# A change to a kernel

A Trainium2 kernel in Tile for eight cores. Each change is traced through the code before it is run; then its result is given, and at the end why.

## The inputs

From the reference program:

~~~python
kernel_name = 'mk_flamingo_gated_d1_seqx_r4_7792cc'
~~~

The reference program's inputs, by name, type and shape, before any split over the cores:

~~~text
x: bfloat16 [16, 128, 1024]
ctx_4096: bfloat16 [16, 128, 1024]
g_xattn: bfloat16 [1]
g_ffn: bfloat16 [1]
L0_xattn_Wq: bfloat16 [1024, 1024]
L0_xattn_Wk: bfloat16 [1024, 256]
L0_xattn_Wv: bfloat16 [1024, 256]
L0_xattn_Wo: bfloat16 [1024, 1024]
L0_ffn_W_gate: bfloat16 [2752, 1024]
L0_ffn_W_up: bfloat16 [2752, 1024]
L0_ffn_W_down: bfloat16 [1024, 2752]
~~~

## The kernel

This version passes the check below.

~~~python
from concourse import bass, mybir
from concourse.libnrt import (
    PhysicalAddress,
    get_dma_mask_from_physical,
    logical_to_physical_core_id,
)
BF = mybir.dt.bfloat16
F32 = mybir.dt.float32
AF = mybir.ActivationFunctionType
ALU = mybir.AluOpType
AX = mybir.AxisListType
ET = mybir.EngineType
GROUPS = [list(range(8))]
ALL8 = ("core_a", "core_b", "hbm")
PIECES = [768, 768, 640, 576]
PIECE_P = [128, 128, 128, 96]
N_ARMS = 512
EPS = 1e-5
def input_shard_spec():
    return {
        "x": (ALL8, None, None),
        "ctx_4096": (ALL8, None, None),
        "L0_ffn_W_gate": (None, ALL8),
        "L0_ffn_W_up": (None, ALL8),
        "L0_ffn_W_down": (ALL8, None),
    }
def kernel(tc, ins, outs):
    nc = tc.nc
    x, ctx = ins["x"], ins["ctx_4096"]
    wq, wk, wv, wo = (ins["L0_xattn_W" + c] for c in "qkvo")
    wg, wu, wd = (ins["L0_ffn_W_" + c] for c in ("gate", "up", "down"))
    out = outs[0]
    with (
        tc.sbuf_pool(name="big", bufs=1) as big,
        tc.sbuf_pool(name="small", bufs=1) as small,
        tc.sbuf_pool(name="rot", bufs=2) as rot,
    ):
        body(tc, nc, big, small, rot, x, ctx, wq, wk, wv, wo, wg, wu, wd,
             ins["g_xattn"], ins["g_ffn"], out)
def body(tc, nc, big, small, rot, x, ctx, wq, wk, wv, wo, wg, wu, wd, g1, g2, out):
    pe, dve, act, pool, sp = nc.tensor, nc.vector, nc.scalar, nc.gpsimd, nc.sync
    def at(shape, off, name, dt=BF):
        return big.tile(shape, dt, name=name, offset=off)
    OW = [0, 24576, 49152, 69632]
    ctx_s = at([128, 2, 1024], 69632, "ctx_s")
    ctxT = at([128, 8, 256], 73728, "ctxT")
    xn = at([128, 2, 1024], 77824, "xn")
    xnT = at([128, 8, 256], 81920, "xnT")
    wk_s = at([128, 8, 256], 88064, "wk_s")
    wv_s = at([128, 8, 256], 92160, "wv_s")
    wq_r = at([128, 8, 1024], 49152, "wq_r")
    wq_s = at([128, 8, 2, 4, 4, 32], 96256, "wq_s")
    wo_s = at([128, 8, 1024], 112640, "wo_s")
    on = 135168
    ngu = []
    for i, w in enumerate(PIECES):
        r = w // PIECE_P[i]
        ngu.append(at([PIECE_P[i], 2, r, 128], on, f"ngu{i}"))
        on += 2 * r * 256
    nd = at([128, 2752], 146944, "nd")
    os_ = 152448
    sgu = []
    for i, w in enumerate(PIECES):
        sgu.append(at([128, 2, w], os_, f"sgu{i}"))
        os_ += 4 * w
    sd = [at([128, 11, 128], 163456 + i * 2816, f"sd{i}") for i in range(2)]
    x_s = at([128, 2, 1024], 169088, "x_s")
    qT = at([128, 2, 2, 4, 128], 173184, "qT")
    kT = at([128, 2, 256], 177280, "kT")
    V = at([128, 2, 8, 34], 178304, "V")
    x1 = at([128, 2, 1024], 187648, "x1", F32)
    gb = small.tile([128, 2], BF, name="gb")
    act.dma_start(out=gb[:, 0:1], in_=g1[None, :].to_broadcast([128, 1]))
    act.dma_start(out=gb[:, 1:2], in_=g2[None, :].to_broadcast([128, 1]))
    for b in range(2):
        sp.dma_start(out=ctx_s[:, b, :], in_=ctx[b])
        act.dma_start(out=x_s[:, b, :], in_=x[b])
    sp.dma_start(out=wk_s[:], in_=wk[:, :].rearrange("(k p) n -> p k n", p=128))
    sp.dma_start(out=wv_s[:], in_=wv[:, :].rearrange("(k p) n -> p k n", p=128))
    wqv = wq[:, :].rearrange("(k p) n -> p k n", p=128)
    for i in range(2):
        sp.dma_start(out=wq_r[:, :, i * 512:(i + 1) * 512], in_=wqv[:, :, i * 512:(i + 1) * 512])
    f0 = 0
    for i, w in enumerate(PIECES):
        for j, src in enumerate((wg, wu)):
            sp.dma_start(
                out=ngu[i][:, j, :, :],
                in_=src[f0:f0 + w, :].rearrange("(p r) d -> p r d", p=PIECE_P[i]),
            )
        f0 += w
    sp.dma_start(out=wo_s[:], in_=wo[:, :].rearrange("(k p) n -> p k n", p=128))
    sp.dma_start(out=nd[:], in_=wd[:, :])
    ident = small.tile([128, 128], BF, name="ident")
    pool.memset(ident[:], 0.0)
    pool.affine_select(out=ident[:], in_=ident[:], compare_op=ALU.not_equal, fill=1.0,
                       base=0, pattern=[[-1, 128]], channel_multiplier=1)
    sel = small.tile([128, 4, 128], BF, name="sel")
    dve.memset(sel[:], 0.0)
    for g in range(4):
        dve.tensor_copy(
            out=sel[:, g, :].rearrange("p (a c) -> p a c", a=1),
            in_=ident[:, g:g + 1].rearrange("p (a c) -> p a c", a=1).to_broadcast([128, 1, 128]),
        )
        for h in range(1, 4):
            dve.tensor_tensor(
                out=sel[:, g, :], in0=sel[:, g, :],
                in1=ident[:, 32 * h + g:32 * h + g + 1].to_broadcast([128, 128]), op=ALU.add)
    eps = small.tile([128, 1], F32, name="eps")
    dve.memset(eps[:], EPS)
    dve.memset(V[:, :, :, 32:33], 1.0)
    tg = small.tile([128, 2], F32, name="tg")
    act.activation(out=tg[:], in_=gb[:], func=AF.Tanh)
    act.preload_act_table_set("natural_log_exp_and_others")
    mbuf = [small.tile([128, 4, 32], BF, name=f"mbuf{u}") for u in range(4)]
    for u in range(4):
        pool.memset(mbuf[u][:], 0.0)
    def norm(src, dst, b, tag):
        st = rot.tile([128, 2, 6], F32, name="st" + tag)
        for i in range(2):
            dve.bn_stats(out=st[:, i, :], in_=src[:, b, i * 512:(i + 1) * 512])
        mv = rot.tile([128, 2], F32, name="mv" + tag)
        dve.bn_aggr(out=mv[:], in_=st[:].rearrange("p a c -> p (a c)"))
        rs = rot.tile([128, 1], F32, name="rs" + tag)
        act.activation(out=rs[:], in_=mv[:, 1:2], func=AF.Ln, bias=eps[:])
        act.activation(out=rs[:], in_=rs[:], func=AF.Exp, scale=-0.5)
        dve.tensor_scalar(out=dst[:, b, :], in0=src[:, b, :], scalar1=mv[:, 0:1],
                          scalar2=rs[:], op0=ALU.subtract, op1=ALU.mult)
    with tc.psum_pool(name="pp", bufs=4) as pp:
        def pt(shape, dt=F32):
            return pp.tile(shape, dt, name="p")
        def transposed(src, dst, b, copy):
            t = pt([128, 8, 128], BF)
            for k in range(8):
                pe.transpose(t[:, k, :], src[:, b, k * 128:(k + 1) * 128], ident[:])
            copy(out=dst[:, :, b * 128:(b + 1) * 128], in_=t[:])
        for b in range(2):
            transposed(ctx_s, ctxT, b, act.copy)
        for b in range(2):
            norm(x_s, xn, b, "a")
        for hq in range(2):
            t = pt([128, 256])
            for k in range(8):
                pe.matmul(t[:], lhsT=wk_s[:, k, hq * 128:(hq + 1) * 128], rhs=ctxT[:, k, :],
                          start=k == 0, stop=k == 7)
            act.copy(out=kT[:, hq, :], in_=t[:])
        for b in range(2):
            t = pt([128, 256])
            for k in range(8):
                pe.matmul(t[:], lhsT=ctxT[:, k, b * 128:(b + 1) * 128], rhs=wv_s[:, k, :],
                          start=k == 0, stop=k == 7)
            act.copy(out=V[:, b, :, 0:32], in_=t[:].rearrange("p (h d) -> p h d", d=32))
        for b in range(2):
            transposed(xn, xnT, b, dve.tensor_copy)
        for hq in range(2):
            src = wq_r[:, :, hq * 512:(hq + 1) * 512].rearrange(
                "p k (h g d) -> p k h g d", h=4, g=4)
            for g in range(4):
                (dve if g < 3 else pool).tensor_copy(
                    out=wq_s[:, :, hq, g, :, :], in_=src[:, :, :, g, :])
        for hq in range(2):
            for g2_ in range(2):
                t = pt([128, 2, 256])
                for gi in range(2):
                    g = g2_ * 2 + gi
                    for k in range(8):
                        w = wq_s[:, k, hq, g, :, :]
                        pe.matmul(t[:, gi, :], lhsT=w.rearrange("p h d -> p (h d)"), rhs=xnT[:, k, :], start=k == 0, stop=k == 7)
                for b in range(2):
                    (act.copy if b else dve.tensor_copy)(
                        out=qT[:, hq, b, g2_ * 2:g2_ * 2 + 2, :], in_=t[:, :, b * 128:(b + 1) * 128])
        WGU = []
        WD = []
        def spread_gu(i):
            w, P = PIECES[i], PIECE_P[i]
            r = w // P
            for j in range(2):
                t = pt([128, r, P], BF)
                for q in range(r):
                    pe.transpose(t[:, q, :], ngu[i][:, j, q, :], ident[:P, :P])
                o = sgu[i][:, j, :].rearrange("d (p r) -> d r p", r=r)
                (act.copy if j else dve.tensor_copy)(out=o, in_=t[:])
            d = at([128, 8, 2, w], OW[i], f"WGU{i}")
            WGU.append(d)
            dv = d[:].rearrange("p r j w -> p r (j w)")
            with tc.collective(replica_groups=GROUPS, shared_outs=[dv], sems=1) as cc:
                inc = cc.remote_dma_broadcast_einops(
                    dv, sgu[i][:].rearrange("p j w -> p (j w)"),
                    remote_sem=cc.sems[0], repeat="R p c -> S p R c")
                cc.wait_inc(cc.sems[0], inc, acquire=[dv])
        def spread_d(i):
            for lo, n in ((0, 6), (6, 5)):
                t = pt([128, n, 128], BF)
                for q in range(n):
                    j = i * 11 + lo + q
                    c = j * 128 if j < 21 else 2624
                    pe.transpose(t[:, q, :], nd[:, c:c + 128], ident[:])
                (dve.tensor_copy if lo else act.copy)(out=sd[i][:, lo:lo + n, :], in_=t[:])
        def send_d(i):
            d = at([128, 8, 11, 128], (88064, 112640)[i], f"WD{i}")
            WD.append(d)
            dv = d[:].rearrange("p r j w -> p r (j w)")
            with tc.collective(replica_groups=GROUPS, shared_outs=[dv], sems=1) as cc:
                inc = cc.remote_dma_broadcast_einops(
                    dv, sd[i][:].rearrange("p j w -> p (j w)"),
                    remote_sem=cc.sems[0], repeat="R p c -> S p R c")
                cc.wait_inc(cc.sems[0], inc, acquire=[dv])
        for i in range(4):
            spread_gu(i)
        for i in range(2):
            spread_d(i)
        attn = at([128, 2, 1024], 135168, "attn")
        attnT = at([128, 8, 256], 139264, "attnT")
        x2n = at([128, 2, 1024], 143360, "x2n")
        x2nT = at([128, 8, 256], 147456, "x2nT")
        with tc.psum_pool(name="ps", bufs=1) as ps:
            for b in range(2):
                for hq in range(2):
                    u = b * 2 + hq
                    s = ps.tile([128, 4, 512], F32, name="s")
                    for g in range(4):
                        for h in range(4):
                            pr = slice(32 * h, 32 * h + 32)
                            pe.matmul(s[:, h, g * 128:(g + 1) * 128], lhsT=qT[pr, hq, b, g, :],
                                      rhs=kT[pr, hq, b * 128:(b + 1) * 128],
                                      start=True, stop=True, tile_position=(32 * h, 0))
                    dve.tensor_reduce(out=mbuf[u][:, :, 0:4],
                                      in_=s[:].rearrange("p h (g k) -> p h g k", g=4),
                                      axis=AX.X, op=ALU.max, negate=True)
                    mt = pt([128, 128], BF)
                    pe.transpose(mt[:], mbuf[u][:].rearrange("p a c -> p (a c)"), ident[:])
                    mT = rot.tile([128, 128], BF, name="mT")
                    act.copy(out=mT[:], in_=mt[:])
                    st_ = ps.tile([128, 4, 512], F32, name="s")
                    for h in range(4):
                        pr = slice(32 * h, 32 * h + 32)
                        pe.matmul(st_[:, h, :], lhsT=kT[pr, hq, b * 128:(b + 1) * 128],
                                  rhs=qT[pr, hq, b, :, :].rearrange("p g q -> p (g q)"),
                                  start=True, stop=False, tile_position=(32 * h, 0))
                    for g in range(4):
                        for h in range(4):
                            pr = slice(32 * h, 32 * h + 32)
                            pe.matmul(st_[:, h, g * 128:(g + 1) * 128], lhsT=sel[pr, g, :],
                                      rhs=mT[pr, :], start=False, stop=g == 3,
                                      tile_position=(32 * h, 0))
                    P = at([128, 4, 4, 128], 179392 + 4096 * (u % 2), f"P{u}")
                    act.activation(out=P[:].rearrange("p h g q -> p h (g q)"), in_=st_[:],
                                   func=AF.Exp, scale=32.0 ** -0.5)
                    for hh in range(2):
                        o = pt([128, 8, 33])
                        for e in range(8):
                            h, g = hh * 2 + e // 4, e % 4
                            pe.matmul(o[:, e, :], lhsT=P[:, h, g, :], rhs=V[:, b, hq * 4 + h, 0:33],
                                      start=True, stop=True)
                        rc = rot.tile([128, 8], F32, name="rc")
                        dve.reciprocal(out=rc[:], in_=o[:, :, 32])
                        c0 = hq * 512 + hh * 256
                        dve.tensor_tensor(
                            out=attn[:, b, c0:c0 + 256].rearrange("p (e d) -> p e d", d=32),
                            in0=o[:, :, 0:32], in1=rc[:].unsqueeze(2).to_broadcast([128, 8, 32]),
                            op=ALU.mult)
                transposed(attn, attnT, b, act.copy)
                for hf in range(2):
                    t = pt([128, 512])
                    for k in range(8):
                        pe.matmul(t[:], lhsT=attnT[:, k, b * 128:(b + 1) * 128],
                                  rhs=wo_s[:, k, hf * 512:(hf + 1) * 512], start=k == 0, stop=k == 7)
                    sl = slice(hf * 512, (hf + 1) * 512)
                    dve.scalar_tensor_tensor(out=x1[:, b, sl], in0=t[:], scalar=tg[:, 0:1],
                                             in1=x_s[:, b, sl], op0=ALU.mult, op1=ALU.add)
                norm(x1, x2n, b, "b")
                transposed(x2n, x2nT, b, dve.tensor_copy)
        for i in range(2):
            send_d(i)
        act.preload_act_table(AF.Silu)
        hT = at([128, 22, 256], 173184, "hT")
        WH = small.tile([128, 8, 128], BF, name="WH")
        for gu in range(2):
            pool.tensor_copy(out=WH[:, :, gu * 64:(gu + 1) * 64], in_=WGU[3][:, :, gu, 512:576])
        pool.memset(hT[0:64, 21, :], 0.0)
        for i in range(4):
            for q in range(PIECES[i] // 128):
                j = 6 * i + q if i < 3 else 17 + q
                t = pt([128, 2, 256])
                for gu in range(2):
                    for k in range(8):
                        pe.matmul(t[:, gu, :], lhsT=WGU[i][:, k, gu, q * 128:(q + 1) * 128],
                                  rhs=x2nT[:, k, :], start=k == 0, stop=k == 7)
                gs = rot.tile([128, 256], BF, name="gs", bufs=3)
                act.activation(out=gs[:], in_=t[:, 0, :], func=AF.Silu)
                dve.tensor_tensor(out=hT[:, j, :], in0=gs[:], in1=t[:, 1, :], op=ALU.mult)
        t = pt([128, 256])
        for k in range(8):
            pe.matmul(t[:], lhsT=WH[:, k, :], rhs=x2nT[:, k, :], start=k == 0, stop=k == 7)
        gs = rot.tile([128, 256], BF, name="gs", bufs=3)
        act.activation(out=gs[64:128, :], in_=t[0:64, :], func=AF.Silu)
        dve.tensor_tensor(out=hT[64:128, 21, :], in0=gs[64:128, :], in1=t[64:128, :], op=ALU.mult)
        outv = out[:, :, :].rearrange("(r b) p d -> b p r d", b=2)
        rv = [at([128, 8, 512], 8192 * pc, f"rv{pc}") for pc in range(4)]
        with (
            tc.psum_pool(name="pd", bufs=4) as pd,
            tc.collective(replica_groups=GROUPS, shared_outs=[r[:] for r in rv], sems=4) as cc,
        ):
            for b in range(2):
                for hf in range(2):
                    pc = b * 2 + hf
                    t = pd.tile([128, 512], F32, name="y")
                    for j in range(22):
                        pe.matmul(t[:], lhsT=hT[:, j, b * 128:(b + 1) * 128],
                                  rhs=WD[j // 11][:, 4 * hf:4 * hf + 4, j % 11, :],
                                  start=j == 0, stop=j == 21)
                    y = at([128, 512], 169088 + 1024 * pc, f"y{pc}")
                    dve.scalar_tensor_tensor(out=y[:], in0=t[:], scalar=tg[:, 1:2],
                                             in1=x1[:, b, hf * 512:(hf + 1) * 512],
                                             op0=ALU.mult, op1=ALU.add)
                    gather(tc, nc, cc, cc.sems[pc], y, rv[pc], outv[b][:, :, hf * 512:(hf + 1) * 512])
def gather(tc, nc, cc, sem, y, rv, ov):
    for arm in tc.SwitchCoreId([ET.Pool, ET.SP], n=N_ARMS):
        rank = arm.logical % 8
        me = int(arm) % 128
        to = logical_to_physical_core_id(arm.logical - rank, arm.node_id_4, trn_type="TRN2")
        if rank == 0:
            cc.wait_entry_barrier(synchronizes=[rv[:]])
            nc.sync.dma_start(out=ov[:, 0, :], in_=y[:])
            cc.wait_inc(sem, 7 * 4, acquire=[rv[:]])
            nc.sync.dma_start(out=ov[:, 1:8, :], in_=rv[:, 1:8, :])
        else:
            mask = get_dma_mask_from_physical(me, to)
            lanes = [e for e in range(16) if mask >> e & 1][:4]
            pa = PhysicalAddress.from_phys(to)
            cc.remote_dma(rv[:, rank, :], y[:], remote_sem=sem, pid=pa.pnc, routing_id=pa.rid,
                          dma_engine_mask=sum(1 << e for e in lanes))
~~~

## The check

Each version is built for the chip and then run in the instruction-level simulator with its race detector on. The run must end, and the outputs must be finite and agree with the reference within bounds. A version can fail by a data race, a semaphore race, a deadlock, NaN or inf, wrong values, a read of memory that it has not written, or a refusal by the build. The simulator fills memory that was never written with NaN and refuses most reads of bytes that still belong to an earlier tile. Tile gives a tile its slot at its first write; tiles of one tag take their slots in the order in which the code first writes them, while other ready work may be reordered; a deadlock over slots is found when the kernel is built.

## Change 1, to the kernel above

~~~diff
--- before.py
+++ after.py
@@ -16,6 +16,7 @@
 PIECE_P = [128, 128, 128, 96]
 N_ARMS = 512
 EPS = 1e-5
+LAST = [(0, 0, 512), (0, 512, 512), (1, 0, 512), (1, 512, 256), (1, 768, 256)]
 def input_shard_spec():
     return {
         "x": (ALL8, None, None),
@@ -69,51 +70,47 @@
     kT = at([128, 2, 256], 177280, "kT")
     V = at([128, 2, 8, 34], 178304, "V")
     x1 = at([128, 2, 1024], 187648, "x1", F32)
+    act.preload_act_table_set("natural_log_exp_and_others")
     gb = small.tile([128, 2], BF, name="gb")
     act.dma_start(out=gb[:, 0:1], in_=g1[None, :].to_broadcast([128, 1]))
     act.dma_start(out=gb[:, 1:2], in_=g2[None, :].to_broadcast([128, 1]))
     for b in range(2):
         sp.dma_start(out=ctx_s[:, b, :], in_=ctx[b])
-        act.dma_start(out=x_s[:, b, :], in_=x[b])
     sp.dma_start(out=wk_s[:], in_=wk[:, :].rearrange("(k p) n -> p k n", p=128))
+    for b in range(2):
+        sp.dma_start(out=x_s[:, b, :], in_=x[b])
     sp.dma_start(out=wv_s[:], in_=wv[:, :].rearrange("(k p) n -> p k n", p=128))
     wqv = wq[:, :].rearrange("(k p) n -> p k n", p=128)
     for i in range(2):
         sp.dma_start(out=wq_r[:, :, i * 512:(i + 1) * 512], in_=wqv[:, :, i * 512:(i + 1) * 512])
-    f0 = 0
-    for i, w in enumerate(PIECES):
+    def load_share(i):
+        f0, w = sum(PIECES[:i]), PIECES[i]
         for j, src in enumerate((wg, wu)):
             sp.dma_start(
                 out=ngu[i][:, j, :, :],
                 in_=src[f0:f0 + w, :].rearrange("(p r) d -> p r d", p=PIECE_P[i]),
             )
-        f0 += w
+    load_share(0)
+    load_share(1)
     sp.dma_start(out=wo_s[:], in_=wo[:, :].rearrange("(k p) n -> p k n", p=128))
+    load_share(2)
+    load_share(3)
     sp.dma_start(out=nd[:], in_=wd[:, :])
     ident = small.tile([128, 128], BF, name="ident")
     pool.memset(ident[:], 0.0)
     pool.affine_select(out=ident[:], in_=ident[:], compare_op=ALU.not_equal, fill=1.0,
                        base=0, pattern=[[-1, 128]], channel_multiplier=1)
     sel = small.tile([128, 4, 128], BF, name="sel")
-    dve.memset(sel[:], 0.0)
-    for g in range(4):
-        dve.tensor_copy(
-            out=sel[:, g, :].rearrange("p (a c) -> p a c", a=1),
-            in_=ident[:, g:g + 1].rearrange("p (a c) -> p a c", a=1).to_broadcast([128, 1, 128]),
-        )
-        for h in range(1, 4):
-            dve.tensor_tensor(
-                out=sel[:, g, :], in0=sel[:, g, :],
-                in1=ident[:, 32 * h + g:32 * h + g + 1].to_broadcast([128, 128]), op=ALU.add)
+    sel1 = small.tile([128, 4], F32, name="sel1")
+    dve.tensor_reduce(out=sel1[:], in_=ident[:].rearrange("p (h r) -> p r h", h=4)[:, 0:4, :],
+                      axis=AX.X, op=ALU.add)
+    dve.tensor_copy(out=sel[:], in_=sel1[:].unsqueeze(2).to_broadcast([128, 4, 128]))
     eps = small.tile([128, 1], F32, name="eps")
     dve.memset(eps[:], EPS)
     dve.memset(V[:, :, :, 32:33], 1.0)
-    tg = small.tile([128, 2], F32, name="tg")
-    act.activation(out=tg[:], in_=gb[:], func=AF.Tanh)
-    act.preload_act_table_set("natural_log_exp_and_others")
-    mbuf = [small.tile([128, 4, 32], BF, name=f"mbuf{u}") for u in range(4)]
-    for u in range(4):
-        pool.memset(mbuf[u][:], 0.0)
+    mbuf = [small.tile([128, 4, 32], BF, name=f"mbuf{u}") for u in range(8)]
+    for u in range(8):
+        (pool if u > 1 else dve).memset(mbuf[u][:], 0.0)
     def norm(src, dst, b, tag):
         st = rot.tile([128, 2, 6], F32, name="st" + tag)
         for i in range(2):
@@ -125,18 +122,23 @@
         act.activation(out=rs[:], in_=rs[:], func=AF.Exp, scale=-0.5)
         dve.tensor_scalar(out=dst[:, b, :], in0=src[:, b, :], scalar1=mv[:, 0:1],
                           scalar2=rs[:], op0=ALU.subtract, op1=ALU.mult)
+    def transposed(pl, src, dst, b, copy):
+        t = pl.tile([128, 8, 128], BF, name="p")
+        for k in range(8):
+            pe.transpose(t[:, k, :], src[:, b, k * 128:(k + 1) * 128], ident[:])
+        copy(out=dst[:, :, b * 128:(b + 1) * 128], in_=t[:])
+    attn = at([128, 2, 1024], 135168, "attn")
+    attnT = at([128, 8, 256], 139264, "attnT")
+    x2n = at([128, 2, 1024], 143360, "x2n")
+    x2nT = at([128, 8, 256], 147456, "x2nT")
+    tg = small.tile([128, 2], F32, name="tg")
+    WGU = [at([128, 8, 2, w], OW[i], f"WGU{i}") for i, w in enumerate(PIECES)]
+    WD = [at([128, 8, 11, 128], (88064, 112640)[i], f"WD{i}") for i in range(2)]
     with tc.psum_pool(name="pp", bufs=4) as pp:
         def pt(shape, dt=F32):
             return pp.tile(shape, dt, name="p")
-        def transposed(src, dst, b, copy):
-            t = pt([128, 8, 128], BF)
-            for k in range(8):
-                pe.transpose(t[:, k, :], src[:, b, k * 128:(k + 1) * 128], ident[:])
-            copy(out=dst[:, :, b * 128:(b + 1) * 128], in_=t[:])
-        for b in range(2):
-            transposed(ctx_s, ctxT, b, act.copy)
-        for b in range(2):
-            norm(x_s, xn, b, "a")
+        for b in range(2):
+            transposed(pp, ctx_s, ctxT, b, act.copy)
         for hq in range(2):
             t = pt([128, 256])
             for k in range(8):
@@ -144,32 +146,38 @@
                           start=k == 0, stop=k == 7)
             act.copy(out=kT[:, hq, :], in_=t[:])
         for b in range(2):
+            norm(x_s, xn, b, "a")
+        for b in range(2):
             t = pt([128, 256])
             for k in range(8):
                 pe.matmul(t[:], lhsT=ctxT[:, k, b * 128:(b + 1) * 128], rhs=wv_s[:, k, :],
                           start=k == 0, stop=k == 7)
             act.copy(out=V[:, b, :, 0:32], in_=t[:].rearrange("p (h d) -> p h d", d=32))
         for b in range(2):
-            transposed(xn, xnT, b, dve.tensor_copy)
-        for hq in range(2):
+            transposed(pp, xn, xnT, b, dve.tensor_copy)
+        gf = small.tile([128, 2], F32, name="gf")
+        dve.tensor_scalar(out=gf[:], in0=gb[:], scalar1=20.0, scalar2=-20.0, op0=ALU.min, op1=ALU.max)
+        act.activation(out=gf[:], in_=gf[:], func=AF.Exp, scale=2.0)
+        dve.tensor_scalar(out=gf[:], in0=gf[:], scalar1=1.0, scalar2=None, op0=ALU.add)
+        dve.reciprocal(out=gf[:], in_=gf[:])
+        dve.tensor_scalar(out=tg[:], in0=gf[:], scalar1=-2.0, scalar2=1.0, op0=ALU.mult, op1=ALU.add)
+        def q_proj(hq):
             src = wq_r[:, :, hq * 512:(hq + 1) * 512].rearrange(
                 "p k (h g d) -> p k h g d", h=4, g=4)
             for g in range(4):
                 (dve if g < 3 else pool).tensor_copy(
                     out=wq_s[:, :, hq, g, :, :], in_=src[:, :, :, g, :])
-        for hq in range(2):
             for g2_ in range(2):
                 t = pt([128, 2, 256])
                 for gi in range(2):
                     g = g2_ * 2 + gi
                     for k in range(8):
-                        w = wq_s[:, k, hq, g, :, :]
-                        pe.matmul(t[:, gi, :], lhsT=w.rearrange("p h d -> p (h d)"), rhs=xnT[:, k, :], start=k == 0, stop=k == 7)
+                        pe.matmul(t[:, gi, :],
+                                  lhsT=wq_s[:, k, hq, g, :, :].rearrange("p h d -> p (h d)"),
+                                  rhs=xnT[:, k, :], start=k == 0, stop=k == 7)
                 for b in range(2):
                     (act.copy if b else dve.tensor_copy)(
                         out=qT[:, hq, b, g2_ * 2:g2_ * 2 + 2, :], in_=t[:, :, b * 128:(b + 1) * 128])
-        WGU = []
-        WD = []
         def spread_gu(i):
             w, P = PIECES[i], PIECE_P[i]
             r = w // P
@@ -179,14 +187,6 @@
                     pe.transpose(t[:, q, :], ngu[i][:, j, q, :], ident[:P, :P])
                 o = sgu[i][:, j, :].rearrange("d (p r) -> d r p", r=r)
                 (act.copy if j else dve.tensor_copy)(out=o, in_=t[:])
-            d = at([128, 8, 2, w], OW[i], f"WGU{i}")
-            WGU.append(d)
-            dv = d[:].rearrange("p r j w -> p r (j w)")
-            with tc.collective(replica_groups=GROUPS, shared_outs=[dv], sems=1) as cc:
-                inc = cc.remote_dma_broadcast_einops(
-                    dv, sgu[i][:].rearrange("p j w -> p (j w)"),
-                    remote_sem=cc.sems[0], repeat="R p c -> S p R c")
-                cc.wait_inc(cc.sems[0], inc, acquire=[dv])
         def spread_d(i):
             for lo, n in ((0, 6), (6, 5)):
                 t = pt([128, n, 128], BF)
@@ -195,70 +195,62 @@
                     c = j * 128 if j < 21 else 2624
                     pe.transpose(t[:, q, :], nd[:, c:c + 128], ident[:])
                 (dve.tensor_copy if lo else act.copy)(out=sd[i][:, lo:lo + n, :], in_=t[:])
-        def send_d(i):
-            d = at([128, 8, 11, 128], (88064, 112640)[i], f"WD{i}")
-            WD.append(d)
-            dv = d[:].rearrange("p r j w -> p r (j w)")
-            with tc.collective(replica_groups=GROUPS, shared_outs=[dv], sems=1) as cc:
-                inc = cc.remote_dma_broadcast_einops(
-                    dv, sd[i][:].rearrange("p j w -> p (j w)"),
-                    remote_sem=cc.sems[0], repeat="R p c -> S p R c")
-                cc.wait_inc(cc.sems[0], inc, acquire=[dv])
-        for i in range(4):
-            spread_gu(i)
-        for i in range(2):
-            spread_d(i)
-        attn = at([128, 2, 1024], 135168, "attn")
-        attnT = at([128, 8, 256], 139264, "attnT")
-        x2n = at([128, 2, 1024], 143360, "x2n")
-        x2nT = at([128, 8, 256], 147456, "x2nT")
-        with tc.psum_pool(name="ps", bufs=1) as ps:
-            for b in range(2):
-                for hq in range(2):
-                    u = b * 2 + hq
-                    s = ps.tile([128, 4, 512], F32, name="s")
-                    for g in range(4):
-                        for h in range(4):
-                            pr = slice(32 * h, 32 * h + 32)
-                            pe.matmul(s[:, h, g * 128:(g + 1) * 128], lhsT=qT[pr, hq, b, g, :],
-                                      rhs=kT[pr, hq, b * 128:(b + 1) * 128],
-                                      start=True, stop=True, tile_position=(32 * h, 0))
-                    dve.tensor_reduce(out=mbuf[u][:, :, 0:4],
-                                      in_=s[:].rearrange("p h (g k) -> p h g k", g=4),
-                                      axis=AX.X, op=ALU.max, negate=True)
-                    mt = pt([128, 128], BF)
-                    pe.transpose(mt[:], mbuf[u][:].rearrange("p a c -> p (a c)"), ident[:])
-                    mT = rot.tile([128, 128], BF, name="mT")
-                    act.copy(out=mT[:], in_=mt[:])
-                    st_ = ps.tile([128, 4, 512], F32, name="s")
-                    for h in range(4):
+        def send(pairs):
+            views = [(d[:].rearrange("p r j w -> p r (j w)"), s_[:].rearrange("p j w -> p (j w)"))
+                     for d, s_ in pairs]
+            with tc.collective(replica_groups=GROUPS, shared_outs=[d for d, _ in views],
+                               sems=len(views)) as cc:
+                incs = [cc.remote_dma_broadcast_einops(d, s_, remote_sem=cc.sems[n],
+                                                       repeat="R p c -> S p R c")
+                        for n, (d, s_) in enumerate(views)]
+                for n, (d, _) in enumerate(views):
+                    cc.wait_inc(cc.sems[n], incs[n], acquire=[d])
+        with tc.psum_pool(name="ps", bufs=2) as ps:
+            def unit(b, hq, p):
+                u = (hq * 2 + b) * 2 + p
+                s = ps.tile([128, 2, 512], F32, name="s")
+                hs = [2 * p, 2 * p + 1]
+                for g in range(4):
+                    for i, h in enumerate(hs):
                         pr = slice(32 * h, 32 * h + 32)
-                        pe.matmul(st_[:, h, :], lhsT=kT[pr, hq, b * 128:(b + 1) * 128],
-                                  rhs=qT[pr, hq, b, :, :].rearrange("p g q -> p (g q)"),
-                                  start=True, stop=False, tile_position=(32 * h, 0))
-                    for g in range(4):
-                        for h in range(4):
-                            pr = slice(32 * h, 32 * h + 32)
-                            pe.matmul(st_[:, h, g * 128:(g + 1) * 128], lhsT=sel[pr, g, :],
-                                      rhs=mT[pr, :], start=False, stop=g == 3,
-                                      tile_position=(32 * h, 0))
-                    P = at([128, 4, 4, 128], 179392 + 4096 * (u % 2), f"P{u}")
-                    act.activation(out=P[:].rearrange("p h g q -> p h (g q)"), in_=st_[:],
-                                   func=AF.Exp, scale=32.0 ** -0.5)
-                    for hh in range(2):
-                        o = pt([128, 8, 33])
-                        for e in range(8):
-                            h, g = hh * 2 + e // 4, e % 4
-                            pe.matmul(o[:, e, :], lhsT=P[:, h, g, :], rhs=V[:, b, hq * 4 + h, 0:33],
-                                      start=True, stop=True)
-                        rc = rot.tile([128, 8], F32, name="rc")
-                        dve.reciprocal(out=rc[:], in_=o[:, :, 32])
-                        c0 = hq * 512 + hh * 256
-                        dve.tensor_tensor(
-                            out=attn[:, b, c0:c0 + 256].rearrange("p (e d) -> p e d", d=32),
-                            in0=o[:, :, 0:32], in1=rc[:].unsqueeze(2).to_broadcast([128, 8, 32]),
-                            op=ALU.mult)
-                transposed(attn, attnT, b, act.copy)
+                        pe.matmul(s[:, i, g * 128:(g + 1) * 128], lhsT=qT[pr, hq, b, g, :],
+                                  rhs=kT[pr, hq, b * 128:(b + 1) * 128],
+                                  start=True, stop=True, tile_position=(32 * h, 0))
+                dve.tensor_reduce(out=mbuf[u][:, hs[0]:hs[0] + 2, 0:4],
+                                  in_=s[:].rearrange("p h (g k) -> p h g k", g=4),
+                                  axis=AX.X, op=ALU.max, negate=True)
+                mt = pt([128, 128], BF)
+                pe.transpose(mt[:], mbuf[u][:].rearrange("p a c -> p (a c)"), ident[:])
+                mT = rot.tile([128, 128], BF, name="mT")
+                act.copy(out=mT[:], in_=mt[:])
+                st_ = ps.tile([128, 2, 512], F32, name="s")
+                for i, h in enumerate(hs):
+                    pr = slice(32 * h, 32 * h + 32)
+                    pe.matmul(st_[:, i, :], lhsT=kT[pr, hq, b * 128:(b + 1) * 128],
+                              rhs=qT[pr, hq, b, :, :].rearrange("p g q -> p (g q)"),
+                              start=True, stop=False, tile_position=(32 * h, 0))
+                for g in range(4):
+                    for i, h in enumerate(hs):
+                        pr = slice(32 * h, 32 * h + 32)
+                        pe.matmul(st_[:, i, g * 128:(g + 1) * 128], lhsT=sel[pr, g, :],
+                                  rhs=mT[pr, :], start=False, stop=g == 3,
+                                  tile_position=(32 * h, 0))
+                P = at([128, 2, 4, 128], 179392 + 2048 * (u % 4), f"P{u}")
+                act.activation(out=P[:].rearrange("p h g q -> p h (g q)"), in_=st_[:],
+                               func=AF.Exp, scale=32.0 ** -0.5)
+                o = pt([128, 8, 33])
+                for e in range(8):
+                    pe.matmul(o[:, e, :], lhsT=P[:, e // 4, e % 4, :],
+                              rhs=V[:, b, hq * 4 + hs[e // 4], 0:33], start=True, stop=True)
+                rc = rot.tile([128, 8], F32, name="rc")
+                dve.reciprocal(out=rc[:], in_=o[:, :, 32])
+                c0 = hq * 512 + p * 256
+                dve.tensor_tensor(
+                    out=attn[:, b, c0:c0 + 256].rearrange("p (e d) -> p e d", d=32),
+                    in0=o[:, :, 0:32], in1=rc[:].unsqueeze(2).to_broadcast([128, 8, 32]),
+                    op=ALU.mult)
+            def out_proj(b):
+                transposed(pp, attn, attnT, b, act.copy)
                 for hf in range(2):
                     t = pt([128, 512])
                     for k in range(8):
@@ -268,64 +260,93 @@
                     dve.scalar_tensor_tensor(out=x1[:, b, sl], in0=t[:], scalar=tg[:, 0:1],
                                              in1=x_s[:, b, sl], op0=ALU.mult, op1=ALU.add)
                 norm(x1, x2n, b, "b")
-                transposed(x2n, x2nT, b, dve.tensor_copy)
-        for i in range(2):
-            send_d(i)
-        act.preload_act_table(AF.Silu)
-        hT = at([128, 22, 256], 173184, "hT")
+                transposed(pp, x2n, x2nT, b, dve.tensor_copy)
+            q_proj(0)
+            unit(0, 0, 0)
+            unit(0, 0, 1)
+            q_proj(1)
+            unit(1, 0, 0)
+            unit(1, 0, 1)
+            spread_gu(0)
+            spread_gu(1)
+            send([(WGU[0], sgu[0]), (WGU[1], sgu[1])])
+            unit(0, 1, 0)
+            unit(0, 1, 1)
+            out_proj(0)
+            unit(1, 1, 0)
+            unit(1, 1, 1)
+            spread_gu(2)
+            spread_gu(3)
+            send([(WGU[2], sgu[2]), (WGU[3], sgu[3])])
+            spread_d(0)
+            spread_d(1)
+            out_proj(1)
+            send([(WD[0], sd[0]), (WD[1], sd[1])])
+    act.preload_act_table(AF.Silu)
+    hT = at([128, 22, 256], 173184, "hT")
+    dve.memset(hT[0:64, 21, :], 0.0)
+    with tc.psum_pool(name="pf", bufs=4) as pf, tc.psum_pool(name="pd", bufs=4) as pd:
+        def gate_up(t, i, q, cols):
+            for gu in range(2):
+                for k in range(8):
+                    pe.matmul(t[:, gu, cols], lhsT=WGU[i][:, k, gu, q * 128:(q + 1) * 128],
+                              rhs=x2nT[:, k, cols], start=k == 0, stop=k == 7)
+        def swish(t, j):
+            gs = rot.tile([128, 256], BF, name="gs", bufs=3)
+            act.activation(out=gs[:], in_=t[:, 0, :], func=AF.Silu)
+            dve.tensor_tensor(out=hT[:, j, :], in0=gs[:], in1=t[:, 1, :], op=ALU.mult)
+        first = [pf.tile([128, 2, 256], F32, name="f") for _ in range(4)]
+        for b in range(2):
+            for q in range(4):
+                gate_up(first[q], 0, q, slice(b * 128, (b + 1) * 128))
+        for q in range(4):
+            swish(first[q], q)
+        for i in range(4):
+            for q in range(4 if i == 0 else 0, PIECES[i] // 128):
+                t = pf.tile([128, 2, 256], F32, name="f")
+                gate_up(t, i, q, slice(0, 256))
+                swish(t, 6 * i + q if i < 3 else 17 + q)
         WH = small.tile([128, 8, 128], BF, name="WH")
         for gu in range(2):
-            pool.tensor_copy(out=WH[:, :, gu * 64:(gu + 1) * 64], in_=WGU[3][:, :, gu, 512:576])
-        pool.memset(hT[0:64, 21, :], 0.0)
-        for i in range(4):
-            for q in range(PIECES[i] // 128):
-                j = 6 * i + q if i < 3 else 17 + q
-                t = pt([128, 2, 256])
-                for gu in range(2):
-                    for k in range(8):
-                        pe.matmul(t[:, gu, :], lhsT=WGU[i][:, k, gu, q * 128:(q + 1) * 128],
-                                  rhs=x2nT[:, k, :], start=k == 0, stop=k == 7)
-                gs = rot.tile([128, 256], BF, name="gs", bufs=3)
-                act.activation(out=gs[:], in_=t[:, 0, :], func=AF.Silu)
-                dve.tensor_tensor(out=hT[:, j, :], in0=gs[:], in1=t[:, 1, :], op=ALU.mult)
-        t = pt([128, 256])
+            dve.tensor_copy(out=WH[:, :, gu * 64:(gu + 1) * 64], in_=WGU[3][:, :, gu, 512:576])
+        t = pf.tile([128, 256], F32, name="f")
         for k in range(8):
             pe.matmul(t[:], lhsT=WH[:, k, :], rhs=x2nT[:, k, :], start=k == 0, stop=k == 7)
         gs = rot.tile([128, 256], BF, name="gs", bufs=3)
         act.activation(out=gs[64:128, :], in_=t[0:64, :], func=AF.Silu)
         dve.tensor_tensor(out=hT[64:128, 21, :], in0=gs[64:128, :], in1=t[64:128, :], op=ALU.mult)
         outv = out[:, :, :].rearrange("(r b) p d -> b p r d", b=2)
-        rv = [at([128, 8, 512], 8192 * pc, f"rv{pc}") for pc in range(4)]
-        with (
-            tc.psum_pool(name="pd", bufs=4) as pd,
-            tc.collective(replica_groups=GROUPS, shared_outs=[r[:] for r in rv], sems=4) as cc,
-        ):
-            for b in range(2):
-                for hf in range(2):
-                    pc = b * 2 + hf
-                    t = pd.tile([128, 512], F32, name="y")
-                    for j in range(22):
-                        pe.matmul(t[:], lhsT=hT[:, j, b * 128:(b + 1) * 128],
-                                  rhs=WD[j // 11][:, 4 * hf:4 * hf + 4, j % 11, :],
-                                  start=j == 0, stop=j == 21)
-                    y = at([128, 512], 169088 + 1024 * pc, f"y{pc}")
-                    dve.scalar_tensor_tensor(out=y[:], in0=t[:], scalar=tg[:, 1:2],
-                                             in1=x1[:, b, hf * 512:(hf + 1) * 512],
-                                             op0=ALU.mult, op1=ALU.add)
-                    gather(tc, nc, cc, cc.sems[pc], y, rv[pc], outv[b][:, :, hf * 512:(hf + 1) * 512])
+        off, rv, ys = 0, [], []
+        for n, (b, c0, w) in enumerate(LAST):
+            rv.append(at([128, 8, w], 16 * off, f"rv{n}"))
+            ys.append(at([128, w], 169088 + 2 * off, f"y{n}"))
+            off += w
+        with tc.collective(replica_groups=GROUPS, shared_outs=[r[:] for r in rv],
+                           sems=len(LAST)) as cc:
+            for n, (b, c0, w) in enumerate(LAST):
+                t = pd.tile([128, w], F32, name="y")
+                for j in range(22):
+                    pe.matmul(t[:], lhsT=hT[:, j, b * 128:(b + 1) * 128],
+                              rhs=WD[j // 11][:, c0 // 128:(c0 + w) // 128, j % 11, :],
+                              start=j == 0, stop=j == 21)
+                dve.scalar_tensor_tensor(out=ys[n][:], in0=t[:], scalar=tg[:, 1:2],
+                                         in1=x1[:, b, c0:c0 + w], op0=ALU.mult, op1=ALU.add)
+                gather(tc, nc, cc, cc.sems[n], ys[n], rv[n], outv[b][:, :, c0:c0 + w])
+def lanes(arm, rank):
+    base = arm.logical - arm.logical % 8
+    src, to = (logical_to_physical_core_id(base + r, arm.node_id_4, trn_type="TRN2")
+               for r in (rank, 0))
+    return PhysicalAddress.from_phys(to), get_dma_mask_from_physical(src, to)
 def gather(tc, nc, cc, sem, y, rv, ov):
     for arm in tc.SwitchCoreId([ET.Pool, ET.SP], n=N_ARMS):
         rank = arm.logical % 8
-        me = int(arm) % 128
-        to = logical_to_physical_core_id(arm.logical - rank, arm.node_id_4, trn_type="TRN2")
         if rank == 0:
             cc.wait_entry_barrier(synchronizes=[rv[:]])
             nc.sync.dma_start(out=ov[:, 0, :], in_=y[:])
-            cc.wait_inc(sem, 7 * 4, acquire=[rv[:]])
+            total = sum(lanes(arm, r)[1].bit_count() for r in range(1, 8))
+            cc.wait_inc(sem, total, acquire=[rv[:]])
             nc.sync.dma_start(out=ov[:, 1:8, :], in_=rv[:, 1:8, :])
         else:
-            mask = get_dma_mask_from_physical(me, to)
-            lanes = [e for e in range(16) if mask >> e & 1][:4]
-            pa = PhysicalAddress.from_phys(to)
+            pa, mask = lanes(arm, rank)
             cc.remote_dma(rv[:, rank, :], y[:], remote_sem=sem, pid=pa.pnc, routing_id=pa.rid,
-                          dma_engine_mask=sum(1 << e for e in lanes))
+                          dma_engine_mask=mask)
~~~

### Trace

1. Hunks, in order.
 - `LAST`: five output pieces, used for `rv`, `ys` and the semaphores.
 - Loads: table preload first, `x_s` on `sp`, `load_share` interleaved with `wo_s`.
 - `sel` is built through the new F32 `sel1`. `mbuf` grows to 8 tiles.
 - `transposed` takes a pool. `attn`, `attnT`, `x2n`, `x2nT`, `WGU`, `WD` are declared early.
 - `tg` is computed by Exp. `q_proj(hq)` becomes a function.
 - `spread_gu` loses its collective. `send` carries pairs with 2 semaphores.
 - `unit` uses half the heads, with `ps` bufs=2 and P of 2048 bytes. The order of units, spreads and projections is new.
 - The FFN moves to pools `pf` and `pd`. `first` splits by `b`. WH is copied on DVE.
 - `gather` uses all engine lanes of the mask.

2. `sel`. `ident[:].rearrange("p (h r) -> p r h", h=4)[:, 0:4, :]` gives [128,4,4]. Summed over h, row p, column r is 1 where p mod 32 = r. The former code added columns `32*h+g` for h=0..3, which is the same value. The copy broadcasts it to [128,4,128] and casts exact 0/1 to bf16. The values match.

3. `tg`. tanh(g) = 1 - 2/(exp(2g)+1). The clamp to ±20 keeps exp finite. `gb` is filled by the two DMAs on `act`. The final operation multiplies by -2 and adds 1, so the formula holds. Exp belongs to the preloaded set.

4. PSUM. `pp` holds 4 slots; the largest tile is [128,8,128] bf16, 2048 bytes, one bank. `ps` holds 2 slots of [128,2,512] F32, 4096 bytes, two banks each. Total 4 + 4 = 8 banks. Later, `pf` 4 and `pd` 4 make 8. Both fit exactly.

5. Row tiles in `unit`. For p=0, h=0 writes bank 0 of `s` and h=1 writes bank 1. Each row tile has its own bank, so the same-bank row-tile collision described in the Trainium skill's "PSUM — Partial Sum Buffer" does not arise. In `st_`, the first matmul covers all 512 columns with `start=True`, and the `sel` matmuls accumulate in the same bank and row tile. The unwritten half of `mbuf[u]` stays 0 from the memset, and `sel[pr]` reads only the rows of its own h in `mT`. Nothing is wrong here.

6. P. Offsets are 179392 + 2048*(u%4), ending at 187584, below `x1` at 187648. u takes (hq*2+b)*2+p = 0..7, and reuse is at distance 4.

7. SBUF placement, byte ranges.
 - `ngu0` 135168–138240, `ngu1` 138240–141312, `ngu2` 141312–143872, `ngu3` 143872–146944.
 - `nd` 146944–152448.
 - `attn` 135168–139264, over `ngu0` and `ngu1`.
 - `attnT` 139264–143360, over `ngu1` and `ngu2`.
 - `x2n` 143360–147456, over `ngu2`, `ngu3`, `nd`.
 - `x2nT` 147456–151552, over `nd`.
 Formerly every `spread_gu(i)` and `spread_d(i)` stood before the first attention unit, so all readers of `ngu*` and `nd` came before the first write of these four tiles. The early `at()` calls alone alter nothing, since the place is taken at first write. The question is whether the new call order still puts the reads first.

8. New order: `q_proj(0)`, `unit(0,0,0)`, `unit(0,0,1)`, `q_proj(1)`, `unit(1,0,0)`, `unit(1,0,1)`, then `spread_gu(0)`. The first unit ends with `dve.tensor_tensor(out=attn[...])`. That is the first write of `attn`, whose bytes are held by `ngu0` and `ngu1`. Those are released only after all their accessors, among them `pe.transpose(t[:, q, :], ngu[i][:, j, q, :], ...)` in `spread_gu(0)` and `spread_gu(1)`. The attn write must therefore wait for them.

9. Could the scheduler pull `spread_gu(0)` forward? Its transposes write `t = pt(...)`, tag `p` with 4 slots, first written in code order. The run by hand:
 - unit 1: `mt` takes a slot and frees it after `act.copy`. `o` takes slot A and stays, as its reader is the blocked attn write.
 - unit 2: `mt` passes, `o` takes B and stays.
 - `q_proj(1)`: two `t` tiles pass through C and D.
 - unit 3: `mt` passes, `o` takes C and stays.
 - unit 4: `mt` passes through D, `o` takes D and stays.
 - `spread_gu(0)`: the first `t` needs a fifth slot.
 Also `rc` has bufs=2, so the third reciprocal waits on a blocked `tensor_tensor`. No slot of `p` frees before `attn` is writable, and `attn` needs `spread_gu(0)` and `spread_gu(1)`, each with two `t` tiles. The cycle closes.

10. Does a second cycle exist that does not depend on the slot count? `out_proj(0)` precedes `spread_gu(2)`. Its copy into `attnT` first writes 139264–143360, held by `ngu2` until `spread_gu(2)` has read it. The projection's `t` is first written by a matmul reading `attnT`, and the tag `p` tiles of `spread_gu(2)` come after that `t`. They cannot be first written before it. This cycle would remain with more `p` slots. `x2n` over `ngu3` and `nd`, against `spread_gu(3)` and `spread_d`, has the same form.

11. `send`. WGU0 0–24576 and WGU1 24576–49152 lie in free space. WGU2 49152–69632 covers `wq_r`, last read in `q_proj(1)`, earlier. WGU3 69632–88064 covers `ctx_s` to `xnT`, read earlier. WD0 88064–110592 covers `wk_s`, `wv_s` and part of `wq_s`. WD1 112640–135168 covers `wo_s`, last read in `out_proj(1)`, which is before the WD send. These moves are in the right order.

12. FFN. In `first`, each gu and b half starts with `start=True` after the previous group in that bank has ended, in disjoint columns, so completed data survive. Row 21 of `hT` has 0:64 zeroed and 64:128 written. WH is filled before its matmuls.

13. Tail. `rv` offsets are 16*off with widths 512,512,512,256,256, ending at 32768, over WGU0 and WGU1. `ys` ends at 173184, where `hT` begins. The wait total is the sum of `bit_count()` over the seven masks from `lanes`, the same function the senders use. How many increments each lane gives is not visible; the former `7 * 4` with four lanes fits one per lane.

14. Weighing. The cycles in steps 9 and 10 follow from byte overlap, release after the last accessor, and tag order, and the one in step 9 also from the four slots of `p`, on any schedule. They are met when slots are assigned, before any simulation. Were the wait not inserted, the overwritten `ngu0` would be read instead; the release rule makes that less likely. The forecast is a deadlock found at build.

Verdict before the run: it deadlocks (chance of passing: 4 in 100).

### Result

The version deadlocked.

~~~text
concourse.bass_interp.DeadlockException: Deadlock detected!
Tile attn_178 (needed by I-379, InstTensorTensor from kernel.py::248) is waiting for a slot of tag 'offset=135168 bytes=4096 bufs=1 align_bytes=32' of pool 'big' (bufs=1); live tiles on the bytes of that tag's free slots: ngu0_112, ngu1_113.
Tile rc_497 (needed by I-498, InstReciprocal from kernel.py::246) is waiting for a slot of tag 'rc' (without tag= or offset=, a tile's tag is its name) of pool 'rot' (bufs=2); all of that tag's slots are held by rc_377, rc_416.
Tile p_539 (needed by I-540, InstMatmult from kernel.py::187) is waiting for a slot of tag 'p' (without tag= or offset=, a tile's tag is its name) of pool 'pp' (bufs=4); all of that tag's slots are held by p_368, p_407, p_488, p_527.
Tile s_705 (needed by I-706, InstMatmult from kernel.py::216) is waiting for a slot of tag 's' (without tag= or offset=, a tile's tag is its name) of pool 'ps' (bufs=2); all of that tag's slots are held by s_592, s_631.
If the tiles on a line above must be live at the same time, raise bufs= for their tag or give some of them another tag.
If tiles on the same bytes must be live at the same time, give one of them other bytes, for example with offset= or a larger ring window.
Core 0, ins I-499, InstTensorTensor from kernel.py::248 deadlocked waiting for instruction I-498, InstReciprocal from kernel.py::246 to complete in instruction I-499
Core 0, ins I-537, InstReciprocal from kernel.py::246 deadlocked waiting for instruction I-498, InstReciprocal from kernel.py::246 to start in instruction I-537
Core 0, ins I-538, InstTensorTensor from kernel.py::248 deadlocked waiting for instruction I-537, InstReciprocal from kernel.py::246 to complete in instruction I-538
Core 0, ins I-541, InstMatmult from kernel.py::187 deadlocked waiting for instruction I-540, InstMatmult from kernel.py::187 to start in instruction I-541
[cut]
~~~

## Trying a fix

Steps 8 and 9 found it: `attn_178` waits for `ngu0_112` and `ngu1_113`, while `rc_497` and `p_539` are the queues behind it. Step 10's second cycle through `attnT` and `x2n` can take the same cure: bytes whose last readers precede these writes.

~~~diff
--- before.py
+++ after.py
@@ -128,8 +128,8 @@
             pe.transpose(t[:, k, :], src[:, b, k * 128:(k + 1) * 128], ident[:])
         copy(out=dst[:, :, b * 128:(b + 1) * 128], in_=t[:])
-    attn = at([128, 2, 1024], 135168, "attn")
-    attnT = at([128, 8, 256], 139264, "attnT")
-    x2n = at([128, 2, 1024], 143360, "x2n")
-    x2nT = at([128, 8, 256], 147456, "x2nT")
+    attn = at([128, 2, 1024], 88064, "attn")
+    attnT = at([128, 8, 256], 92160, "attnT")
+    x2n = at([128, 2, 1024], 129024, "x2n")
+    x2nT = at([128, 8, 256], 135168, "x2nT")
     tg = small.tile([128, 2], F32, name="tg")
     WGU = [at([128, 8, 2, w], OW[i], f"WGU{i}") for i, w in enumerate(PIECES)]
~~~

`attn` and `attnT` replace `wk_s` and `wv_s`, dead before the units; `x2n` uses the gap 129024–133120. All three end in `out_proj(1)`, before the `WD` send. `x2nT` outlives that send, so it takes 135168–139264, whose readers are `spread_gu(0)` and `spread_gu(1)`, before `out_proj(0)`. No further space is needed. The remaining risk is the untested lane masks and counts in `gather`, or the paired sends; a pass is still more likely. Chance of passing: 77 in 100.

The patched version passed the check.

The run bears out the new offsets and clears the forecast's doubts about lane counts and paired sends in the check; the patched version was not run on a chip. The patch cures the fault and keeps the new call order. It gives up some freedom: `WD0` now also waits for the last reads of `attn` and `attnT` in `out_proj(1)`, and `WD1` for those of `x2n`. The four moves were not tested singly.

## Why change 1 failed

The deciding rule is Tile's: a tile placed by offset is first written only after the last use of earlier tiles on its bytes, and tiles of one tag are first written in code order. If a reader's own tile can be first written only after that first write, the reader can never release those bytes. Here the first `t` of `spread_gu(0)` needs a slot of `p`, and all four are held by `o` tiles whose readers wait, directly or through `rc`, for the first write of `attn`. Before the change, all `spread_gu` and `spread_d` calls stood before the first attention unit, so the shared bytes had already been read.

On a chip. The build stops while the instructions are being ordered, so no program exists and nothing reaches a chip.

The trace in hindsight. The forecast was right. Steps 7 to 9 decided it: byte overlap, the moved reads, the exhausted tag. The message bears out the slot run of step 9: by the diff's hunk header, kernel.py::187 is `pe.transpose(t[:, q, :], ngu[i][:, j, q, :], ident[:P, :P])`, so the waiting `p` tile is the first `t` of `spread_gu(0)`, the fifth slot that the trace names. The prediction for `rc`, two held and the third waiting, is confirmed as well. The second cycle, in step 10, was not run alone. The patched version removes it: `attnT` and `x2n` leave the `ngu*` and `nd` bytes, and `x2nT` takes only bytes of `ngu0` and `ngu1`, whose reads in `spread_gu(0)` and `spread_gu(1)` come before `out_proj(0)`.

To carry over. When calls are reordered in a kernel with fixed offsets, list for each tile the last reader of the bytes it takes, and check that this reader's own pool tag can still advance before the tile's first write.
